# A change to a kernel

A Trainium2 kernel in raw Bass. Each change is traced through the code before it is run; then its result is given, and at the end why.

## The inputs

From the reference program:

~~~python
kernel_name = 'mk_rec_standalone_d1_rec_r8_88d6e7'
~~~

The reference program's inputs, by name, type and shape:

~~~text
r_visual: float32 [2048, 256]
r_user_id: int32 [2048]
r_hour: int32 [2048]
r_scale: float32 [2048, 1]
r_gender: int32 [2048]
r_age: int32 [2048]
r_attribute: int32 [2048]
L0_rec_user_emb: float32 [125000, 64]
L0_rec_hour_emb: float32 [24, 64]
L0_rec_gender_emb: float32 [2, 64]
L0_rec_age_emb: float32 [8, 64]
L0_rec_attr_emb: float32 [40, 64]
L0_rec_visu_w: float32 [64, 256]
L0_rec_visu_b: float32 [64]
L0_rec_fm_w: float32 [2, 125074]
L0_rec_fm_b: float32 [2]
L0_rec_w1: float32 [512, 384]
L0_rec_b1: float32 [512]
L0_rec_w2: float32 [512, 512]
L0_rec_b2: float32 [512]
L0_rec_w3: float32 [2, 512]
L0_rec_b3: float32 [2]
~~~

## The kernel

This version passes the check below. Parts that the changes do not touch are left out, as marked.

~~~python
import concourse.bass as bass
from concourse import mybir
from contextlib import ExitStack
P = 128
ROWS = 2048
GROUP = 256
TILES_PER_GROUP = GROUP // P
GROUPS = ROWS // GROUP
TILES = ROWS // P
EMB = 64
VIS = 256
HIDDEN = 512
HALF = HIDDEN // 2
KT = HIDDEN // P
FIELD_SIZES = (24, 2, 8, 40)
LOOKUP = sum(FIELD_SIZES)
BIAS_ROWS = 2
ROWS_A = LOOKUP + BIAS_ROWS
ROWS_B = LOOKUP - FIELD_SIZES[0]
USERS = 125000
VOCAB = USERS + LOOKUP
TAB_COLS = 2 * EMB + 4
SMALL = 4
REST_COLS = EMB + SMALL
FM_COLS = TAB_COLS + REST_COLS
ALONE = TILES - 2
FOLD_COLS = 2 * P
EARLY_COLS = FOLD_COLS + 3
VISW_COLS = 2 * EMB + 1
ADDED_TILES = 2
def rec_program(nc, visual, user_ids, lookup_inputs, scale_cols, user_emb, fm_user, hidden1_w, fold_w,
# ... lines 32 to 36 left out
    ALU = mybir.AluOpType
    ACT = mybir.ActivationFunctionType
    ctx = ExitStack()
    with ctx:
        def sb(name, shape, dt=fp32):
            return ctx.enter_context(nc.sbuf_tensor(name, shape, dt))
        def pb(name, shape, dt=fp32):
            return ctx.enter_context(nc.psum_tensor(name, shape, dt))
        def sem(name):
            return ctx.enter_context(nc.semaphore(name))
        def r(ap):
            return ap.bitcast(fp32r)
        ids = sb("ids", [P, TILES], i32)
        lookup_in = sb("lookup_in", [P, GROUPS, 2, GROUP], i32)
        scale_c = sb("scale_c", [P, TILES])
        vis_in = sb("vis_in", [P, GROUPS, 2, GROUP])
        early = sb("early", [P, EARLY_COLS])
        fold_t = early[:, 0:FOLD_COLS].rearrange("p (n r) -> p n r", n=2)
# ... lines 55 to 58 left out
        visw = visw_in[:, 0:2 * EMB].rearrange("p (k d) -> p k d", k=2)
        visb = visw_in[:, 2 * EMB:VISW_COLS]
        ident = sb("ident", [P, P])
        fold_bias = sb("fold_bias", [P, HIDDEN])
        w1_raw = sb("w1_raw", [P, HIDDEN])
# ... lines 64 to 67 left out
        b2_b = out_b[:, 0, :]
        w3_b = out_b[:, 1:3, :]
        warm = sb("warm", [P, HIDDEN], bf16)
        visw_both = sb("visw_both", [P, 2, P])
        visw_lo = visw_both[:, :, 0:EMB]
        visw_hi = visw_both[:, :, EMB:P]
        w1_hi = sb("w1_hi", [P, HIDDEN])
        w1_lo = sb("w1_lo", [P, HIDDEN])
        w2_hi = sb("w2_hi", [P, KT, HIDDEN])
        w2_lo = sb("w2_lo", [P, KT, HIDDEN])
        fold_hi = sb("fold_hi", [P, HIDDEN])
        fold_lo = sb("fold_lo", [P, HIDDEN])
        norm_sink = sb("norm_sink", [ROWS_A, 2, EMB])
        tab_all = sb("tab_all", [P, FM_COLS])
        id_neg = sb("id_neg", [P, 2, TILES])
        id_wrap = sb("id_wrap", [P, 2, TILES])
        emb_idx = sb("emb_idx", [P, TILES], i32)
        fm_idx = sb("fm_idx", [P, TILES], i32)
        user_rows = sb("user_rows", [P, TILES, EMB])
        fm_rows = sb("fm_rows", [P, TILES, 2])
        scale_signed = sb("scale_signed", [P, 2, GROUP])
        scale_part = sb("scale_part", [P, 2, GROUP])
        hot_scaled = sb("hot_scaled", [P, 2, GROUP])
        hot = sb("hot", [P, 2, GROUP])
        vis_hi = sb("vis_hi", [P, 2, 2, GROUP])
        vis_lo = sb("vis_lo", [P, 2, 2, GROUP])
        vis_rest = sb("vis_rest", [P, GROUP])
        xa_hi = sb("xa_hi", [P, 2, GROUP])
        xa_lo = sb("xa_lo", [P, 2, GROUP])
        h_hi = sb("h_hi", [P, 2, KT, GROUP])
        h_lo = sb("h_lo", [P, 2, KT, GROUP])
        face_scaled = sb("face_scaled", [P, 2, TILES_PER_GROUP, EMB])
        fm_sum = sb("fm_sum", [P, TILES, EMB])
        fm_small = sb("fm_small", [P, TILES, SMALL + REST_COLS])
        small = sb("small", [P, TILES, SMALL])
        fm_rest = sb("fm_rest", [P, TILES, EMB])
        fm_total = sb("fm_total", [P, TILES, EMB])
        norm_out = sb("norm_out", [P, TILES, EMB])
        total_out = sb("total_out", [P, TILES, EMB])
        sum_sq = sb("sum_sq", [P, TILES])
        user_norm = sb("user_norm", [P, TILES])
        scale2 = sb("scale2", [P, TILES])
        norms = sb("norms", [P, 4, TILES])
        base_lin = sb("base_lin", [P, TILES, 2])
        base = sb("base", [P, TILES, 2])
        hidden2 = sb("hidden2", [P, ADDED_TILES, HIDDEN])
        dot_sink = sb("dot_sink", [P, 4, HIDDEN])
        w3_diff = sb("w3_diff", [P, HIDDEN])
        mlp = sb("mlp", [P, TILES, 2])
        half_dots = sb("half_dots", [P, 2])
        last_base = sb("last_base", [P, 2])
        logits = sb("logits", [P, ALONE, 2])
        top = sb("top", [P, ALONE])
        shifted = sb("shifted", [P, ALONE, 2])
        expd = sb("expd", [P, TILES, 2])
# ... lines 123 to 127 left out
        ps_xa = pb("ps_xa", [P, 512])
        ps_h = [pb(f"ps_h{j}", [P, 2, GROUP]) for j in range(2)]
        ps_fm = pb("ps_fm", [P, 512])
        ps_l2 = [pb(f"ps_l2_{j}", [P, HIDDEN]) for j in range(4)]
# ... lines 132 to 151 left out
        tables_tanh = sem("tables_tanh")
        fold_done = sem("fold_done")
        fold_hi_done = sem("fold_hi_done")
        fold_lo_done = sem("fold_lo_done")
        w1_hi_done = sem("w1_hi_done")
        w1_lo_done = sem("w1_lo_done")
        w2_hi_done = [sem(f"w2_hi_done{k}") for k in range(KT)]
        w2_lo_done = [sem(f"w2_lo_done{k}") for k in range(KT)]
        tab_signed = sem("tab_signed")
        tab_done = sem("tab_done")
        warm_zeroed = sem("warm_zeroed")
        bias_zeroed = sem("bias_zeroed")
        fold_marked = sem("fold_marked")
        fold_seeded = sem("fold_seeded")
        dots_done = sem("dots_done")
        scale_rounded = sem("scale_rounded")
        scale_merged = sem("scale_merged")
        hots_ready = sem("hots_ready")
        plain_ready = sem("plain_ready")
        visw_hi_done = sem("visw_hi_done")
        visw_lo_done = sem("visw_lo_done")
        vis_hi_done = sem("vis_hi_done")
        vis_lo_done = sem("vis_lo_done")
        vis_ready = sem("vis_ready")
        vis_rest_done = sem("vis_rest_done")
        vis_summed = sem("vis_summed")
        xa_ready = sem("xa_ready")
        xa_hi_done = sem("xa_hi_done")
        xa_lo_done = sem("xa_lo_done")
        h_ready = sem("h_ready")
        first_ready = sem("first_ready")
        first_hi_done = sem("first_hi_done")
        first_lo_done = sem("first_lo_done")
        h_hi_done = sem("h_hi_done")
        h_lo_done = sem("h_lo_done")
        fm_ready = sem("fm_ready")
        fm_face_done = sem("fm_face_done")
        fm_taken = sem("fm_taken")
        l2_ready = sem("l2_ready")
        l2_seeded = sem("l2_seeded")
        user_norm_done = sem("user_norm_done")
        users_added = sem("users_added")
        totals_ready = sem("totals_ready")
        sum_sq_done = sem("sum_sq_done")
        half_done = sem("half_done")
        base_done = sem("base_done")
        logits_shifted = sem("logits_shifted")
        exp_done = sem("exp_done")
        early_logits = sem("early_logits")
        early_top = sem("early_top")
        early_sums = sem("early_sums")
        early_inv = sem("early_inv")
        alone_low = sem("alone_low")
        alone_exp = sem("alone_exp")
        probs_done = sem("probs_done")
        def tiles(g):
            return slice(g * TILES_PER_GROUP, (g + 1) * TILES_PER_GROUP)
        def codes(g):
            return lookup_in[:, g, 0, :]
        def scales(g):
            return lookup_in[:, g, 1, :].bitcast(fp32)
        def fold_bank(half):
            return (ps_fm, ps_l2[2])[half][:, 0:HALF]
        def xa_bank(g):
            return ps_fm if g == 1 else ps_xa
        def inputs_of(g):
            return xa_bank(g)[:, GROUP:2 * GROUP]
        def first_bank(m):
            return ps_h[m][:, 0, :] if m < 2 else ps_l2[3][:, (m - 2) * GROUP:(m - 1) * GROUP]
        def first_part(n):
            return (ps_h[n][:, 0, :], slice(n, n + 1)) if n < 2 else (ps_l2[3][:], slice(2, 4))
        def last_half(half):
            return ps_l2[(3, 0)[half]][:, half * HALF:(half + 1) * HALF]
        block = ctx.enter_context(nc.Block())
        @block.sync
        def _(sp):
            def group_in(g):
                sp.dma_start(vis_in[:, g], visual[:, g]).then_inc(visual_in[g], 16)
                sp.dma_start(lookup_in[:, g], lookup_inputs[:, g]).then_inc(lookups_in[g], 16)
            def w2_chunk(k):
                sp.dma_start(w2_raw[:, k, :], w2[:, k, :]).then_inc(w2_in[k], 16)
            sp.dma_start(ids[:], user_ids).then_inc(ids_in, 16)
            sp.dma_start(early[:], early_in_dram).then_inc(early_in, 16)
            sp.dma_start(fold_w_sb[:], fold_w).then_inc(fold_in, 16)
            sp.dma_start(visw_in[:], visu_w).then_inc(visw_in_done, 16)
            group_in(0)
            sp.dma_start(w1_raw[:], hidden1_w).then_inc(w1_in, 16)
            sp.dma_start(ident[:], identity).then_inc(ident_in, 16)
            sp.dma_start(vis_in[:, 1], visual[:, 1]).then_inc(visual_in[1], 16)
            w2_chunk(0)
            w2_chunk(1)
            w2_chunk(2)
            w2_chunk(3)
            sp.dma_start(lookup_in[:, 1], lookup_inputs[:, 1]).then_inc(lookups_in[1], 16)
# ... lines 246 to 255 left out
        def _(pool):
            def gather_users(lo, hi):
                for t in range(lo, hi):
                    nc.gpsimd.indirect_dma_start(
                        out=user_rows[:, t, :], out_offset=None, in_=user_emb,
                        in_offset=bass.IndirectOffsetOnAxis(ap=emb_idx[:, t:t + 1], axis=0),
                    ).then_inc(user_in[t // TILES_PER_GROUP], 16)
            nc.gpsimd.memset(fold_bias[:], 0.0).then_inc(bias_zeroed, 1)
            pool.wait_ge(emb_idx_ready, 1)
# ... lines 265 to 273 left out
            for g in range(GROUPS):
                pool.wait_ge(user_in[g], 16 * TILES_PER_GROUP)
                pool.wait_ge(fm_face_done, g + 1)
                nc.gpsimd.tensor_tensor(out=fm_rest[:, tiles(g), :], in0=fm_small[:, tiles(g), SMALL:SMALL + EMB],
                                        in1=user_rows[:, tiles(g), :], op=ALU.add).then_inc(users_added, 1)
                pool.wait_ge(users_added, g + 1)
                pool.wait_ge(fm_taken, g + 1)
                nc.gpsimd.tensor_tensor(out=fm_total[:, tiles(g), :], in0=fm_sum[:, tiles(g), :],
                                        in1=fm_rest[:, tiles(g), :], op=ALU.add).then_inc(totals_ready, 1)
            both = lambda x: x.rearrange("p (t a) -> p t a", a=1).to_broadcast([P, ALONE, 2])
            pool.wait_ge(dots_done, ALONE)
            pool.wait_ge(base_done, 1)
            nc.gpsimd.tensor_tensor(out=logits[:], in0=mlp[:, 0:ALONE, :], in1=base[:, 0:ALONE, :],
                                    op=ALU.add).then_inc(early_logits, 1)
            pool.wait_ge(early_top, 1)
            nc.gpsimd.tensor_tensor(out=shifted[:], in0=logits[:], in1=both(top[:]),
                                    op=ALU.subtract).then_inc(logits_shifted, 1)
            pool.wait_ge(exp_done, 1)
            nc.gpsimd.tensor_tensor(out=denom[:, 0:ALONE], in0=expd[:, 0:ALONE, 0], in1=expd[:, 0:ALONE, 1],
                                    op=ALU.add).then_inc(early_sums, 1)
            pool.wait_ge(early_inv, 1)
            nc.gpsimd.tensor_tensor(out=probs[:, 0:ALONE, :], in0=expd[:, 0:ALONE, :], in1=both(inv[:, 0:ALONE]),
                                    op=ALU.mult).then_inc(probs_done, 1)
        @block.scalar
        def _(act):
            def round_scale(g, parity):
                act.wait_ge(lookups_in[g], 16)
                if g >= 2:
                    act.wait_ge(scale_merged, g - 1)
                nc.scalar.activation(scale_signed[:, parity, :].bitcast(fp32r), scales(g), ACT.Copy,
                                     scale=sign_of).then_inc(scale_rounded, 1)
            def visual_hi(g, parity):
                act.wait_ge(visual_in[g], 16)
                nc.scalar.activation(r(vis_hi[:, parity, :, :]), vis_in[:, g], ACT.Copy).then_inc(vis_hi_done, 1)
            def projection_rest(g):
                act.wait_ge(vis_ready, g + 1)
                if g >= 1:
                    act.wait_ge(vis_summed, g)
                nc.scalar.activation(vis_rest[EMB:P, :], xa_bank(g)[0:EMB, 0:GROUP],
                                     ACT.Copy).then_inc(vis_rest_done, 1)
            def inputs_hi(g, parity):
                act.wait_ge(xa_ready, g + 1)
                act.wait_ge(vis_summed, g + 1)
                nc.scalar.activation(r(xa_hi[:, parity, :]), inputs_of(g), ACT.Identity,
                                     bias=visb).then_inc(xa_hi_done, 1)
            def fm_scale(g, parity):
                act.wait_ge(fm_ready, g + 1)
                ps = ps_fm[:, 0:TILES_PER_GROUP * FM_COLS].rearrange("p (t c) -> p t c", c=FM_COLS)
                nc.scalar.activation(fm_small[:, tiles(g), :], ps[:, :, 2 * EMB:FM_COLS], ACT.Copy)
                for t in range(TILES_PER_GROUP):
                    tile = g * TILES_PER_GROUP + t
                    last = nc.scalar.activation(face_scaled[:, parity, t, :], ps[:, t, 0:EMB], ACT.Copy,
                                                scale=scale_c[:, tile:tile + 1])
                last.then_inc(fm_face_done, 1)
            def user_norms(g):
                act.wait_ge(user_in[g], 16 * TILES_PER_GROUP)
                for t in range(g * TILES_PER_GROUP, (g + 1) * TILES_PER_GROUP):
                    last = nc.scalar.activation(norm_out[:, t, :], user_rows[:, t, :], ACT.Square,
                                                accum_out=user_norm[:, t:t + 1])
                last.then_inc(user_norm_done, 1)
            def total_norms(g):
                act.wait_ge(totals_ready, g + 1)
                for t in range(g * TILES_PER_GROUP, (g + 1) * TILES_PER_GROUP):
                    last = nc.scalar.activation(total_out[:, t, :], fm_total[:, t, :], ACT.Square,
                                                accum_out=sum_sq[:, t:t + 1])
                last.then_inc(sum_sq_done, 1)
            def hidden_hi(g, parity, j):
                act.wait_ge(h_ready, (g - 1) * 2 + j + 1)
                nc.scalar.activation(r(h_hi[:, parity, 2 * j:2 * j + 2, :]), ps_h[j][:],
                                     ACT.Relu).then_inc(h_hi_done, 1)
            def first_hi(n):
                bank, ks = first_part(n)
                act.wait_ge(first_ready, n + 1)
                nc.scalar.activation(r(h_hi[:, 0, ks, :]).rearrange("p k r -> p (k r)"), bank,
                                     ACT.Relu).then_inc(first_hi_done, 1)
            def seed(tile):
                if tile >= 4:
                    act.wait_ge(dots_done, tile - 3)
                elif tile == 2:
                    act.wait_ge(fold_lo_done, 2)
                else:
                    act.wait_ge(first_lo_done, 3)
                nc.scalar.activation(ps_l2[tile % 4][:], b2_b, ACT.Copy).then_inc(l2_seeded, 1)
            def fold_half_hi(half):
                act.wait_ge(fold_done, half + 1)
                hc = slice(half * HALF, (half + 1) * HALF)
                nc.scalar.activation(r(fold_hi[:, hc]), fold_bank(half), ACT.Copy).then_inc(fold_hi_done, 1)
            def w2_split(k):
                act.wait_ge(w2_in[k], 16)
                nc.scalar.activation(r(w2_hi[:, k, :]), w2_raw[:, k, :], ACT.Copy).then_inc(w2_hi_done[k], 1)
            act.wait_ge(bias_zeroed, 1)
            nc.scalar.dma_start(fold_bias[LOOKUP:LOOKUP + 1, :], bias1).then_inc(bias_in, 16)
            act.wait_ge(early_in, 16)
            nc.scalar.activation(fold_t[EMB:P, 0, :], fold_t[EMB:P, 0, :], ACT.Tanh)
            nc.scalar.activation(fold_t[:, 1, :], fold_t[:, 1, :], ACT.Tanh).then_inc(tables_tanh, 1)
            act.wait_ge(visw_in_done, 16)
            nc.scalar.activation(r(visw_hi), visw, ACT.Copy).then_inc(visw_hi_done, 1)
            fold_half_hi(0)
            visual_hi(0, 0)
            round_scale(0, 0)
            fold_half_hi(1)
            projection_rest(0)
            act.wait_ge(w1_in, 16)
            nc.scalar.activation(r(w1_hi[:]), w1_raw[:], ACT.Copy).then_inc(w1_hi_done, 1)
            visual_hi(1, 1)
            inputs_hi(0, 0)
# ... lines 380 to 388 left out
            inputs_hi(1, 1)
            act.wait_ge(tab_in, 16)
            nc.scalar.activation(tab[:, 0:EMB], tab[:, 0:EMB], ACT.Tanh).then_inc(act_step, 1)
            act.wait_ge(act_step, 1)
            nc.scalar.activation(norm_sink[:, 0, :], tab[0:ROWS_A, EMB:2 * EMB], ACT.Square,
                                 accum_out=tab[0:ROWS_A, 2 * EMB + 2:2 * EMB + 3])
            nc.scalar.activation(norm_sink[:, 1, :], tab[0:ROWS_A, 0:EMB], ACT.Square,
                                 accum_out=tab[0:ROWS_A, 2 * EMB + 3:2 * EMB + 4]).then_inc(act_step, 1)
            act.wait_ge(act_step, 2)
            nc.scalar.activation(r(tab_all[:, 0:TAB_COLS]), tab[:], ACT.Copy, scale=sign_of).then_inc(tab_signed, 1)
            visual_hi(2, 0)
            act.wait_ge(out_rows_in, 16)
            seed(2)
            hidden_hi(1, 1, 0)
# ... lines 403 to 407 left out
            for g in range(1, GROUPS - 2):
# ... lines 409 to 412 left out
                if g == 1:
                    act.wait_ge(scale_c_in, 16)
                    fm_scale(0, 0)
                else:
# ... lines 417 to 445 left out
            total_norms(GROUPS - 1)
            act.wait_ge(logits_shifted, 1)
            nc.scalar.activation(expd[:, 0:ALONE, :], shifted[:], ACT.Exp).then_inc(exp_done, 1)
            for n in range(2):
                act.wait_ge(alone_low, n + 1)
                nc.scalar.activation(expd[:, ALONE + n, :], negated[:, n, :], ACT.Exp, bias=lowest[:, n:n + 1],
                                     scale=-1.0, accum_out=denom[:, ALONE + n:ALONE + n + 1]).then_inc(alone_exp, 1)
        @block.vector
        def _(dve):
            linked = [0]
            def link(ins):
                linked[0] += 1
                ins.then_inc(dve_step, 1)
                dve.wait_ge(dve_step, linked[0])
            def merge_scale(g, parity):
                dve.wait_ge(scale_rounded, g + 1)
                nc.vector.scalar_tensor_tensor(out=scale_part[:, parity, :], in0=scales(g), scalar=rest_of,
                                               in1=scale_signed[:, parity, :], op0=ALU.mult,
                                               op1=ALU.add).then_inc(scale_merged, 1)
            def plain_hot(g, parity):
                nc.vector.tensor_scalar(r(hot[:, parity, :]), codes(g), code_of, None,
                                        ALU.is_equal).then_inc(plain_ready, 1)
            def scaled_hot(g, parity):
                dve.wait_ge(scale_merged, g + 1)
                nc.vector.scalar_tensor_tensor(out=r(hot_scaled[:, parity, :]), in0=codes(g), scalar=code_of,
                                               in1=scale_part[:, parity, :], op0=ALU.is_equal,
                                               op1=ALU.mult).then_inc(hots_ready, 1)
            def make_hots(g, parity):
                merge_scale(g, parity)
                plain_hot(g, parity)
                scaled_hot(g, parity)
            def visual_lo(g, parity):
                dve.wait_ge(vis_hi_done, g + 1)
                nc.vector.tensor_tensor(r(vis_lo[:, parity, :, :]), vis_in[:, g], vis_hi[:, parity, :, :],
                                        ALU.subtract).then_inc(vis_lo_done, 1)
            def sum_projection(g):
                dve.wait_ge(vis_rest_done, g + 1)
                nc.vector.tensor_tensor(out=inputs_of(g)[EMB:P, :], in0=xa_bank(g)[EMB:P, 0:GROUP],
                                        in1=vis_rest[EMB:P, :], op=ALU.add).then_inc(vis_summed, 1)
            def inputs_lo(g, parity):
                dve.wait_ge(xa_hi_done, g + 1)
                nc.vector.scalar_tensor_tensor(out=r(xa_lo[:, parity, :]), in0=inputs_of(g), scalar=visb,
                                               in1=xa_hi[:, parity, :], op0=ALU.add,
                                               op1=ALU.subtract).then_inc(xa_lo_done, 1)
            def hidden_lo(g, parity, j):
                dve.wait_ge(h_hi_done, (g - 1) * 2 + j + 1)
                nc.vector.scalar_tensor_tensor(out=r(h_lo[:, parity, 2 * j:2 * j + 2, :]), in0=ps_h[j][:],
                                               scalar=0.0, in1=h_hi[:, parity, 2 * j:2 * j + 2, :],
                                               op0=ALU.max, op1=ALU.subtract).then_inc(h_lo_done, 1)
            def first_lo(n):
                bank, ks = first_part(n)
                dve.wait_ge(first_hi_done, n + 1)
                nc.vector.scalar_tensor_tensor(out=r(h_lo[:, 0, ks, :]).rearrange("p k r -> p (k r)"), in0=bank,
                                               scalar=0.0, in1=h_hi[:, 0, ks, :].rearrange("p k r -> p (k r)"),
                                               op0=ALU.max, op1=ALU.subtract).then_inc(first_lo_done, 1)
            def fm_take(g, parity):
                dve.wait_ge(fm_face_done, g + 1)
                ps = ps_fm[:, 0:TILES_PER_GROUP * FM_COLS].rearrange("p (t c) -> p t c", c=FM_COLS)
                nc.vector.tensor_tensor(out=fm_sum[:, tiles(g), :], in0=ps[:, :, EMB:2 * EMB],
                                        in1=face_scaled[:, parity, :, :], op=ALU.add).then_inc(fm_taken, 1)
            def output_dots(tile):
                dve.wait_ge(l2_ready, tile + 1)
                rows = ps_l2[tile % 4][:]
                if tile < ADDED_TILES:
                    link(nc.vector.tensor_tensor(out=hidden2[:, tile, :], in0=rows, in1=b2_b, op=ALU.add))
                    rows = hidden2[:, tile, :]
                nc.vector.scalar_tensor_tensor(
                    out=dot_sink[:, tile % 4, :], in0=rows, scalar=0.0, in1=w3_diff[:], op0=ALU.max, op1=ALU.mult,
                    accum_out=mlp[:, tile, 0:1]).then_inc(dots_done, 1)
            def fold_half_lo(half):
                dve.wait_ge(fold_hi_done, half + 1)
                hc = slice(half * HALF, (half + 1) * HALF)
                nc.vector.tensor_tensor(r(fold_lo[:, hc]), fold_bank(half), fold_hi[:, hc],
                                        ALU.subtract).then_inc(fold_lo_done, 1)
            def w2_rest(k):
                dve.wait_ge(w2_hi_done[k], 1)
                nc.vector.tensor_tensor(r(w2_lo[:, k, :]), w2_raw[:, k, :], w2_hi[:, k, :],
                                        ALU.subtract).then_inc(w2_lo_done[k], 1)
            nc.vector.memset(warm[:], 0.0).then_inc(warm_zeroed, 1)
            nc.vector.memset(mlp[:], 0.0)
            nc.vector.memset(half_dots[:], 0.0)
            dve.wait_ge(ids_in, 16)
            for n, (size, idx, ready) in enumerate(((USERS, emb_idx, emb_idx_ready), (VOCAB, fm_idx, fm_idx_ready))):
                link(nc.vector.tensor_scalar(id_neg[:, n, :], ids[:], 0.0, float(size), ALU.is_lt, ALU.mult))
                link(nc.vector.tensor_tensor(id_wrap[:, n, :], id_neg[:, n, :], ids[:], ALU.add))
                nc.vector.tensor_scalar(idx[:], id_wrap[:, n, :], 0.0, float(size - 1), ALU.max,
                                        ALU.min).then_inc(ready, 1)
# ... lines 533 to 538 left out
            nc.vector.tensor_tensor(r(visw_lo), visw, visw_hi,
                                    ALU.subtract).then_inc(visw_lo_done, 1)
            fold_half_lo(0)
            visual_lo(0, 0)
# ... lines 543 to 546 left out
            dve.wait_ge(w1_hi_done, 1)
            nc.vector.tensor_tensor(r(w1_lo[:]), w1_raw[:], w1_hi[:], ALU.subtract).then_inc(w1_lo_done, 1)
            visual_lo(1, 1)
            inputs_lo(0, 0)
# ... lines 551 to 565 left out
            nc.vector.scalar_tensor_tensor(out=r(tab_all[:, 0:EMB]), in0=tab[:, 0:EMB], scalar=rest_of,
                                           in1=tab_all[:, 0:EMB], op0=ALU.mult, op1=ALU.add).then_inc(tab_done, 1)
            nc.vector.tensor_tensor(r(tab_all[:, TAB_COLS:FM_COLS]), tab[:, EMB:TAB_COLS],
                                    tab_all[:, EMB:TAB_COLS], ALU.subtract).then_inc(tab_done, 1)
            hidden_lo(1, 1, 0)
            hidden_lo(1, 1, 1)
# ... lines 572 to 610 left out
            link(nc.vector.tensor_tensor(small[:], fm_small[:, :, 0:SMALL],
                                         fm_small[:, :, SMALL + EMB:SMALL + REST_COLS], ALU.add))
            nc.vector.tensor_tensor(base_lin[:], small[:, :, 0:2], fm_rows[:], ALU.add)
            dve.wait_ge(user_norm_done, GROUPS)
            link(nc.vector.tensor_tensor(norms[:, 0, :], user_norm[:], small[:, :, 2], ALU.add))
            link(nc.vector.tensor_tensor(norms[:, 1, :], scale2[:], small[:, :, 3], ALU.mult))
            link(nc.vector.tensor_tensor(norms[:, 2, :], norms[:, 0, :], norms[:, 1, :], ALU.add))
            dve.wait_ge(sum_sq_done, GROUPS)
            link(nc.vector.tensor_tensor(norms[:, 3, :], sum_sq[:], norms[:, 2, :], ALU.subtract))
            for j in range(2):
                last = nc.vector.scalar_tensor_tensor(out=base[:, :, j], in0=norms[:, 3, :], scalar=0.5,
                                                      in1=base_lin[:, :, j], op0=ALU.mult, op1=ALU.add)
            last.then_inc(base_done, 1)
            output_dots(TILES - 3)
            def alone_shift(n, added):
                link(nc.vector.scalar_tensor_tensor(out=negated[:, n, :], in0=mlp[:, ALONE + n, :], scalar=-1.0,
                                                    in1=added, op0=ALU.mult, op1=ALU.subtract))
                nc.vector.tensor_tensor(lowest[:, n:n + 1], negated[:, n, 0:1], negated[:, n, 1:2],
                                        ALU.min).then_inc(alone_low, 1)
            def alone_probs(n):
                dve.wait_ge(alone_exp, n + 1)
                link(nc.vector.reciprocal(inv[:, ALONE + n:ALONE + n + 1], denom[:, ALONE + n:ALONE + n + 1]))
                nc.vector.tensor_scalar(probs[:, ALONE + n, :], expd[:, ALONE + n, :],
                                        inv[:, ALONE + n:ALONE + n + 1], None,
                                        ALU.mult).then_inc(probs_done, 1)
# ... lines 636 to 640 left out
            for half in range(2):
                hc = slice(half * HALF, (half + 1) * HALF)
                if half:
                    dve.wait_ge(early_sums, 1)
                    nc.vector.reciprocal(inv[:, 0:ALONE], denom[:, 0:ALONE]).then_inc(early_inv, 1)
                    dve.wait_ge(half_done, 1)
                    link(nc.vector.tensor_tensor(last_base[:], base[:, TILES - 1, :], half_dots[:], ALU.add))
                dve.wait_ge(l2_ready, TILES - 1 + half + 1)
                nc.vector.scalar_tensor_tensor(
                    out=dot_sink[:, 3, hc], in0=last_half(half), scalar=0.0, in1=w3_diff[:, hc],
                    op0=ALU.max, op1=ALU.mult,
                    accum_out=(mlp[:, TILES - 1, 0:1] if half else half_dots[:, 0:1])).then_inc(half_done, 1)
            dve.wait_ge(half_done, 2)
            alone_shift(1, last_base[:])
            alone_probs(0)
            alone_probs(1)
        @block.tensor
        def _(pe):
            def project_hi(g, parity):
                pe.wait_ge(vis_hi_done, g + 1)
                for k in range(2):
                    nc.tensor.matmul(xa_bank(g)[:, 0:GROUP], r(visw_both[:, k, :]), r(vis_hi[:, parity, k, :]),
                                     start=(k == 0), stop=False)
            def project_lo(g, parity):
                pe.wait_ge(vis_lo_done, g + 1)
                for k in range(2):
                    last = nc.tensor.matmul(xa_bank(g)[:, 0:GROUP], r(visw_both[:, k, :]), r(vis_lo[:, parity, k, :]),
                                            start=False, stop=(k == 1))
                last.then_inc(vis_ready, 1)
            def project(g, parity):
                project_hi(g, parity)
                project_lo(g, parity)
            def transpose_users(g):
                pe.wait_ge(user_in[g], 16 * TILES_PER_GROUP)
                pe.wait_ge(vis_rest_done, g + 1)
                for t in range(TILES_PER_GROUP):
                    last = nc.tensor.matmul(inputs_of(g)[0:EMB, t * P:(t + 1) * P],
                                            user_rows[:, g * TILES_PER_GROUP + t, :], ident[:],
                                            start=True, stop=True, is_transpose=True)
                last.then_inc(xa_ready, 1)
            def layer1_tables(m, parity, start=True):
                o = ps_h[m // 2][:, m % 2, :]
                mc = slice(m * P, (m + 1) * P)
                nc.tensor.matmul(o, r(fold_hi[:, mc]), r(hot_scaled[:, parity, :]), start=start, stop=False)
                nc.tensor.matmul(o, r(fold_lo[0:ROWS_A, mc]), r(hot_scaled[0:ROWS_A, parity, :]),
                                 start=False, stop=False)
            def layer1_hi(m, parity):
                o = ps_h[m // 2][:, m % 2, :]
                mc = slice(m * P, (m + 1) * P)
                nc.tensor.matmul(o, r(w1_hi[:, mc]), r(xa_hi[:, parity, :]), start=False, stop=False)
                nc.tensor.matmul(o, r(w1_lo[:, mc]), r(xa_hi[:, parity, :]), start=False, stop=False)
            def layer1_lo(m, parity, stop=True):
                last = nc.tensor.matmul(ps_h[m // 2][:, m % 2, :], r(w1_hi[:, m * P:(m + 1) * P]),
                                        r(xa_lo[:, parity, :]), start=False, stop=stop)
                if m % 2 == 1:
                    last.then_inc(h_ready, 1)
            def layer1(g, parity):
                pe.wait_ge(hots_ready, g + 1)
                pe.wait_ge(xa_lo_done, g + 1)
                for m in range(KT):
                    layer1_tables(m, parity)
                    layer1_hi(m, parity)
                    layer1_lo(m, parity)
            def lookups(g, parity):
                pe.wait_ge(plain_ready, g + 1)
                if g >= 1:
                    pe.wait_ge(fm_taken, g)
                for t in range(TILES_PER_GROUP):
                    o = ps_fm[:, t * FM_COLS:(t + 1) * FM_COLS]
                    h = r(hot[:, parity, t * P:(t + 1) * P])
                    last = nc.tensor.matmul(o, h, r(tab_all[:]), start=True, stop=True)
                last.then_inc(fm_ready, 1)
            def layer2(g, parity, t, users=None):
                tile = 2 * g + t
                if tile >= ADDED_TILES:
                    pe.wait_ge(l2_seeded, tile - ADDED_TILES + 1)
                o = ps_l2[tile % 4][:]
                tc = slice(t * P, (t + 1) * P)
                for k in range(KT):
                    if t == 0 and k % 2 == 0:
                        pe.wait_ge(h_lo_done, (g - 1) * 2 + k // 2 + 1)
                    hi = r(h_hi[:, parity, k, tc])
                    nc.tensor.matmul(o, hi, r(w2_hi[:, k, :]), start=(k == 0 and tile < ADDED_TILES), stop=False,
                                     skip_group_check=True)
                    nc.tensor.matmul(o, hi, r(w2_lo[:, k, :]), start=False, stop=False, skip_group_check=True)
                    last = nc.tensor.matmul(o, r(h_lo[:, parity, k, tc]), r(w2_hi[:, k, :]), start=False,
                                            stop=(k == KT - 1), skip_group_check=True)
                    if k == 0 and users is not None:
                        transpose_users(users)
                last.then_inc(l2_ready, 1)
            def first_layer2():
                for k in range(KT):
                    part = min(k, 2) + 1
                    pe.wait_ge(first_hi_done, part)
                    pe.wait_ge(w2_hi_done[k], 1)
                    for t in range(TILES_PER_GROUP):
                        nc.tensor.matmul(ps_l2[t][:], r(h_hi[:, 0, k, t * P:(t + 1) * P]), r(w2_hi[:, k, :]),
                                         start=(k == 0), stop=False)
                    pe.wait_ge(first_lo_done, part)
                    for t in range(TILES_PER_GROUP):
                        nc.tensor.matmul(ps_l2[t][:], r(h_lo[:, 0, k, t * P:(t + 1) * P]), r(w2_hi[:, k, :]),
                                         start=False, stop=False)
                transpose_users(1)
                for k in range(KT):
                    pe.wait_ge(w2_lo_done[k], 1)
                    for t in range(TILES_PER_GROUP):
                        last = nc.tensor.matmul(ps_l2[t][:], r(h_hi[:, 0, k, t * P:(t + 1) * P]), r(w2_lo[:, k, :]),
                                                start=False, stop=(k == KT - 1))
                        if k == KT - 1:
                            last.then_inc(l2_ready, 1)
            def last_layer2(half):
                pe.wait_ge(l2_seeded, TILES - ADDED_TILES + half)
                hc = slice(half * HALF, (half + 1) * HALF)
                tc = slice(P, 2 * P)
                o = last_half(half)
                for k in range(KT):
                    hi = r(h_hi[:, 1, k, tc])
                    nc.tensor.matmul(o, hi, r(w2_hi[:, k, hc]), start=False, stop=False, skip_group_check=True)
                    nc.tensor.matmul(o, hi, r(w2_lo[:, k, hc]), start=False, stop=False, skip_group_check=True)
                    last = nc.tensor.matmul(o, r(h_lo[:, 1, k, tc]), r(w2_hi[:, k, hc]), start=False,
                                            stop=(k == KT - 1), skip_group_check=True)
                last.then_inc(l2_ready, 1)
            def keep_warm(count, bank):
                for _ in range(count):
                    last = nc.tensor.matmul(bank, warm[:, 0:P], warm[:], start=True, stop=True)
                return last
            pe.wait_ge(warm_zeroed, 1)
            keep_warm(1, ps_fm[:])
            keep_warm(1, ps_l2[2][:]).then_inc(fold_marked, 1)
            keep_warm(8, ps_l2[3][:])
            pe.wait_ge(fold_seeded, 2)
            pe.wait_ge(tables_tanh, 1)
            pe.wait_ge(fold_in, 16)
            for half in range(2):
                hc = slice(half * HALF, (half + 1) * HALF)
                for n in range(2):
                    last = nc.tensor.matmul(fold_bank(half), fold_t[:, n, :], fold_w_sb[:, n, hc], start=False,
                                            stop=(n == 1), skip_group_check=True)
                last.then_inc(fold_done, 1)
            keep_warm(3, ps_l2[0][:])
            pe.wait_ge(visw_lo_done, 1)
            project(0, 0)
            keep_warm(2, ps_l2[0][:])
            pe.wait_ge(hots_ready, 1)
            for m in range(KT):
                pe.wait_ge(fold_lo_done, m // 2 + 1)
                nc.tensor.matmul(first_bank(m), r(fold_hi[:, m * P:(m + 1) * P]), r(hot_scaled[:, 0, :]),
                                 start=(m < 3), stop=False)
                nc.tensor.matmul(first_bank(m), r(fold_lo[0:ROWS_A, m * P:(m + 1) * P]),
                                 r(hot_scaled[0:ROWS_A, 0, :]), start=False, stop=False)
            pe.wait_ge(ident_in, 16)
            transpose_users(0)
            project_hi(1, 1)
            pe.wait_ge(w1_lo_done, 1)
            pe.wait_ge(xa_hi_done, 1)
            for m in range(2):
                nc.tensor.matmul(first_bank(m), r(w1_hi[:, m * P:(m + 1) * P]), r(xa_hi[:, 0, :]), start=False,
# ... lines 798 to 800 left out
            project_lo(1, 1)
            pe.wait_ge(xa_lo_done, 1)
            for m in range(KT):
                if m >= 2:
# ... lines 805 to 810 left out
                if m != 2:
                    last.then_inc(first_ready, 1)
            first_layer2()
            layer1(1, 1)
            project(2, 0)
            for g in range(1, GROUPS - 2):
                parity = g % 2
                layer2(g, parity, 0, users=(2 if g == 1 else None))
                if g == 1:
                    pe.wait_ge(tab_done, 2)
                    lookups(0, 0)
                else:
# ... lines 823 to 837 left out
def kernel(r_visual, r_user_id, r_hour, r_scale, r_gender, r_age, r_attribute, L0_rec_user_emb,
# ... lines 839 to 906 left out
    aps = [nc.dram_tensor(name, a.shape, mybir.dt.from_np(a.dtype), kind="ExternalInput").ap()
           for name, a in arrays.items()]
    out = nc.dram_tensor("out", (P, TILES, 2), mybir.dt.float32, kind="ExternalOutput").ap()
# ... lines 910 to 913 left out
~~~

## The check

Each version is built for the chip and then run in the instruction-level simulator with its race detector on. The run must end, and the outputs must be finite and agree with the reference within bounds. A version can fail by a data race, a semaphore race, a deadlock, NaN or inf, wrong values, a read of memory that it has not written, or a refusal by the build. The simulator fills memory that was never written with NaN and refuses most reads of bytes that still belong to an earlier tile. The race detector takes semaphore waits and drains, with what follows from them, as order. Queue order serves between TensorE's matmuls and transposes, except in the row-tile case below; on another engine it does not order a compute instruction's write after an earlier compute instruction's read, whatever the distance. It also counts as data races, when nothing orders them, two engines on one PSUM bank and 32-partition quadrant, reads included; two matmuls from different row tiles of one tiling mode into one bank and quadrant; and two Pool instructions in which different Q7 cores both read or both write the same 16 partitions, the cores being counted from each operand's start partition. A wait on an engine's compute instruction covers its earlier compute instructions. Most reads of SBUF or PSUM bytes last written under another tensor's name are refused, padding included.

## Change 1, to the kernel above

~~~diff
--- before.py
+++ after.py
@@ -92,6 +92,7 @@
         vis_hi = sb("vis_hi", [P, 2, 2, GROUP])
         vis_lo = sb("vis_lo", [P, 2, 2, GROUP])
         vis_rest = sb("vis_rest", [P, GROUP])
+        vis_sum = sb("vis_sum", [P, GROUP])
         xa_hi = sb("xa_hi", [P, 2, GROUP])
         xa_lo = sb("xa_lo", [P, 2, GROUP])
         h_hi = sb("h_hi", [P, 2, KT, GROUP])
@@ -176,6 +177,7 @@
         vis_rest_done = sem("vis_rest_done")
         vis_summed = sem("vis_summed")
         xa_ready = sem("xa_ready")
+        xa_vis_hi_done = sem("xa_vis_hi_done")
         xa_hi_done = sem("xa_hi_done")
         xa_lo_done = sem("xa_lo_done")
         h_ready = sem("h_ready")
@@ -214,8 +216,10 @@
             return (ps_fm, ps_l2[2])[half][:, 0:HALF]
         def xa_bank(g):
             return ps_fm if g == 1 else ps_xa
-        def inputs_of(g):
-            return xa_bank(g)[:, GROUP:2 * GROUP]
+        def users_of(g):
+            return xa_bank(g)[:, GROUP:GROUP + P]
+        def user_part(x, parity, t):
+            return x[0:EMB, parity, t * P:(t + 1) * P]
         def first_bank(m):
             return ps_h[m][:, 0, :] if m < 2 else ps_l2[3][:, (m - 2) * GROUP:(m - 1) * GROUP]
         def first_part(n):
@@ -312,10 +316,14 @@
                 nc.scalar.activation(vis_rest[EMB:P, :], xa_bank(g)[0:EMB, 0:GROUP],
                                      ACT.Copy).then_inc(vis_rest_done, 1)
             def inputs_hi(g, parity):
+                act.wait_ge(vis_summed, g + 1)
+                nc.scalar.activation(r(xa_hi[EMB:P, parity, :]), vis_sum[EMB:P, :], ACT.Identity,
+                                     bias=visb[EMB:P, :]).then_inc(xa_vis_hi_done, 1)
                 act.wait_ge(xa_ready, g + 1)
-                act.wait_ge(vis_summed, g + 1)
-                nc.scalar.activation(r(xa_hi[:, parity, :]), inputs_of(g), ACT.Identity,
-                                     bias=visb).then_inc(xa_hi_done, 1)
+                for t in range(TILES_PER_GROUP):
+                    last = nc.scalar.activation(r(user_part(xa_hi, parity, t)), users_of(g)[t * EMB:(t + 1) * EMB, :],
+                                                ACT.Copy)
+                last.then_inc(xa_hi_done, 1)
             def fm_scale(g, parity):
                 act.wait_ge(fm_ready, g + 1)
                 ps = ps_fm[:, 0:TILES_PER_GROUP * FM_COLS].rearrange("p (t c) -> p t c", c=FM_COLS)
@@ -480,13 +488,19 @@
                                         ALU.subtract).then_inc(vis_lo_done, 1)
             def sum_projection(g):
                 dve.wait_ge(vis_rest_done, g + 1)
-                nc.vector.tensor_tensor(out=inputs_of(g)[EMB:P, :], in0=xa_bank(g)[EMB:P, 0:GROUP],
+                nc.vector.tensor_tensor(out=vis_sum[EMB:P, :], in0=xa_bank(g)[EMB:P, 0:GROUP],
                                         in1=vis_rest[EMB:P, :], op=ALU.add).then_inc(vis_summed, 1)
             def inputs_lo(g, parity):
+                dve.wait_ge(xa_vis_hi_done, g + 1)
+                nc.vector.scalar_tensor_tensor(out=r(xa_lo[EMB:P, parity, :]), in0=vis_sum[EMB:P, :],
+                                               scalar=visb[EMB:P, :], in1=xa_hi[EMB:P, parity, :], op0=ALU.add,
+                                               op1=ALU.subtract)
                 dve.wait_ge(xa_hi_done, g + 1)
-                nc.vector.scalar_tensor_tensor(out=r(xa_lo[:, parity, :]), in0=inputs_of(g), scalar=visb,
-                                               in1=xa_hi[:, parity, :], op0=ALU.add,
-                                               op1=ALU.subtract).then_inc(xa_lo_done, 1)
+                for t in range(TILES_PER_GROUP):
+                    last = nc.vector.tensor_tensor(r(user_part(xa_lo, parity, t)),
+                                                   users_of(g)[t * EMB:(t + 1) * EMB, :],
+                                                   user_part(xa_hi, parity, t), ALU.subtract)
+                last.then_inc(xa_lo_done, 1)
             def hidden_lo(g, parity, j):
                 dve.wait_ge(h_hi_done, (g - 1) * 2 + j + 1)
                 nc.vector.scalar_tensor_tensor(out=r(h_lo[:, parity, 2 * j:2 * j + 2, :]), in0=ps_h[j][:],
@@ -672,12 +686,9 @@
                 project_lo(g, parity)
             def transpose_users(g):
                 pe.wait_ge(user_in[g], 16 * TILES_PER_GROUP)
-                pe.wait_ge(vis_rest_done, g + 1)
-                for t in range(TILES_PER_GROUP):
-                    last = nc.tensor.matmul(inputs_of(g)[0:EMB, t * P:(t + 1) * P],
-                                            user_rows[:, g * TILES_PER_GROUP + t, :], ident[:],
-                                            start=True, stop=True, is_transpose=True)
-                last.then_inc(xa_ready, 1)
+                pe.wait_ge(vis_summed, g + 1)
+                nc.tensor.matmul(users_of(g), user_rows[:, tiles(g), :].rearrange("p t d -> p (t d)"), ident[:],
+                                 start=True, stop=True, is_transpose=True).then_inc(xa_ready, 1)
             def layer1_tables(m, parity, start=True):
                 o = ps_h[m // 2][:, m % 2, :]
                 mc = slice(m * P, (m + 1) * P)
~~~

### Trace

**Step 1. The diff, hunk by hunk.**
- New SBUF tensor `vis_sum` [128, 256] fp32: one buffer, 1 KiB per partition.
- New semaphore `xa_vis_hi_done`.
- `inputs_of(g)` (columns 256:512) becomes `users_of(g)` (columns 256:384, all partitions). `user_part` selects partitions 0:64, a parity and 128 columns.
- `inputs_hi`: the visual half comes from `vis_sum` with a bias; the user half comes from PSUM in two copies without bias.
- `sum_projection`: the output moves from PSUM to `vis_sum[EMB:P]`.
- `inputs_lo`: one operation becomes three.
- `transpose_users`: one 128x128 transpose replaces two 128x64 ones, and the wait becomes `vis_summed`.

**Step 2. Transpose shapes.** `user_rows[:, tiles(g), :]` is [128, 2, 64]. The merge `p (t d)` is contiguous and gives [128, 128]. Transposed, output partition t*64+d and column p hold element d of row p of tile t. `users_of(g)[64:128, :]` is therefore tile 1, and it goes to `xa_hi[0:64, parity, 128:256]`. Tile 0 goes from partitions 0:64 to columns 0:128. These are the positions the old two transposes filled. fp32 in and fp32 PSUM out match; the output is 512 bytes inside one bank, bytes 1024 to 1536. `user_in[g]` is still awaited at 32, so both tiles' rows have landed.

**Step 3. Are the shifted operands legal?** ScalarE reads PSUM 64:128 and writes SBUF 0:64; it is a one-input copy like `projection_rest` in the other direction. For t=1 the VectorE subtraction has in0 at PSUM partition 64 and in1 at SBUF partition 0. The Trainium skill, on VectorE instructions without a wait, describes both the hang and the compiler's refusal in terms of two SBUF inputs with differing starts. Here only one input is in SBUF. In `inputs_lo`'s visual operation, `vis_sum`, `visb` and `xa_hi` all start at 64. `sum_projection` has its one SBUF input at 64. Each VectorE instruction has at most one PSUM tensor input. Nothing printed gives a refusal.

**Step 4. Is the bias lost on users?** The old Identity added `visb[0:64]` to the users; the new Copy adds nothing. The packing of `visw_in` is left out. The concatenated user embedding has no projection bias, so the old result agrees with the reference if those entries are zero. Both the high and low parts drop it consistently. The visual half keeps `visb[EMB:P, :]`, so values stand on that reading.

**Step 5. PSUM accumulation bits.** `start=True` now clears bits in all four quadrants of the bank, not two. Is a group open there? `project_lo(0,0)` finished with `stop` before `transpose_users(0)`. For g=1, `project_lo(1,1)` precedes `first_layer2`, hence `transpose_users(1)`. The clearing leaves data alone, and later `project_hi` and `lookups` start anew. Nothing is lost.

**Step 6. Bank conflicts.** The transpose now writes quadrants 2 and 3, where `sum_projection` reads. `pe.wait_ge(vis_summed, g + 1)` orders that read first; that DVE operation itself waited `vis_rest_done` g+1, so ACT's read of quadrants 0 and 1 is finished too. ACT then reads users after `xa_ready`, and DVE after `xa_hi_done`, so they are sequential. Next PE write of `ps_xa`: `project(2, 0)` follows `layer1(1, 1)`, which waits `xa_lo_done` 2. `lookups(0, 0)` in `ps_fm` stands behind the same wait, so group 1's users have been read. Only the last of the three `inputs_lo` operations increments, and a wait on it covers the earlier two.

**Step 7. Semaphore totals.** Per group, `xa_vis_hi_done`, `xa_hi_done`, `xa_lo_done`, `xa_ready` and `vis_summed` each gain one: values 1, 2 and 8 after groups 0, 1 and 7. Waits at g+1 match. Each has one incrementing engine.

**Step 8. Earlier write of `xa_hi`.** ACT writes the visual half after `vis_summed` g+1 without waiting for `xa_ready`. Can `layer1(0)` still be reading at g=2? `vis_summed` 3 follows `vis_rest_done` 3, then `vis_ready` 3, produced by `project(2, 0)`. PE issued that after all of `layer1(1,1)` and the first group's matmuls, and its matmuls complete in order. The old parity-0 readers are done. `xa_lo` is protected by the same chain plus `xa_vis_hi_done`.

**Step 9. `vis_sum` overwritten.** It has no parity. Before, groups 0 and 1 summed into different banks. Readers for g are ACT `inputs_hi(g)` and DVE `inputs_lo(g)`; the writer is `sum_projection(g + 1)`. The ACT reader is closed by `dve.wait_ge(xa_vis_hi_done, g + 1)` earlier on DVE. The DVE reader needs more, because queue order does not cover a write after an earlier read there. At g+1=2, the wait on `vis_rest_done` 3 reaches `project(2,0)` and thus `xa_lo_done` 2: ordered. For later groups, `ps_xa` reuse demands that same order, but the loop body is left out.

**Step 10. The g+1=1 case.** `sum_projection(1)` waits `vis_rest_done` 2, from `vis_ready` 2, from `project_lo(1, 1)`. PE issues that just before `pe.wait_ge(xa_lo_done, 1)`, so this chain alone does not include `inputs_lo(0, 0)`. Another chain exists: `first_ready` comes after the `xa_lo_done` wait, then `first_hi`, then `first_lo`. If either `projection_rest(1)` follows a `first_hi` on ACT, or `sum_projection(1)` follows a `first_lo` or a linked instruction on DVE, the order is present. ACT lines 380 to 388 and DVE lines 551 to 565 are left out. The place stays open; the printed lines neither close it nor show the race.

**Step 11. Deadlock from the stricter wait.** For `transpose_users(0)`, PE needs `vis_summed` 1. That needs `project(0,0)`, already issued, and `projection_rest(0)`, which ACT issues before waiting for `w1_in`. DVE must have `sum_projection(0)` before `inputs_lo(0,0)`, since the old `inputs_hi(0)` required it; the visible waits between depend on no transpose. For `transpose_users(1)`, DVE reaches `sum_projection(1)` before `inputs_lo(1)`. A cycle would need DVE to wait on `l2_ready` or another later PE result first; no printed line does. In the steady loop the PE and DVE order is partly unseen, so this rests there.

**Step 12. Unwritten data and space.** Only `vis_sum[EMB:P]` is read, and `sum_projection` writes all 256 columns first. All of `xa_hi` and `xa_lo` is covered: 64:128 by the visual operation, 0:64 by two halves. The 1 KiB growth is small, and the full total cannot be formed from the printed lines.

**Step 13. Weighing.** No certain fault was found. First in rank is the possible write-after-read race on single-buffered `vis_sum` at group 1; next is a possible cycle through the stricter PE wait. Both need particular unseen orders. The riskiest new PSUM access, the full-height transpose, is closed by `pe.wait_ge(vis_summed, g + 1)`. The forecast is a pass, with the `vis_sum` reuse as the main doubt.

Verdict before the run: it passes the check (chance of passing: 67 in 100).

### Result

The version passed the check.

## Why change 1 passed

A near version failed with a data race:

~~~text
PsumBankConflict: PSUM bank conflict (core 0): PE WRITE(ps_xa) and the earlier DVE READ(ps_xa) both use PSUM bank 0, partitions 64-95, and nothing orders them: the earlier instruction is DVE instruction #18 and engine PE is only synchronized with DVE instructions through #17.
Prior Instruction I-559 : DVE TensorTensor wait:S[vis_rest_done]>=1 out=[dt.float32@vis_sum_set+16384:[[256, 64], [1, 256]]] in=[dt.float32@ps_xa_set+32768:[[512, 64], [1, 256]], dt.float32@vis_rest_set+16384:[[256, 64], [1, 256]]] op=AluOpType.add  update:S[vis_summed]++1
[cut]
~~~

From that version to this one:

~~~diff
--- before.py
+++ after.py
@@ -687,5 +687,5 @@
             def transpose_users(g):
                 pe.wait_ge(user_in[g], 16 * TILES_PER_GROUP)
-                pe.wait_ge(vis_rest_done, g + 1)
+                pe.wait_ge(vis_summed, g + 1)
                 nc.tensor.matmul(users_of(g), user_rows[:, tiles(g), :].rearrange("p t d -> p (t d)"), ident[:],
                                  start=True, stop=True, is_transpose=True).then_inc(xa_ready, 1)
~~~

The most fragile place is the transpose in `transpose_users`. The old one wrote `inputs_of(g)[0:EMB, ...]`, partitions 0 to 63. The new one writes `users_of(g)`, all 128 partitions of the bank whose partitions 64 to 127 `sum_projection` reads through `xa_bank(g)[EMB:P, 0:GROUP]`. The columns differ, but the rule goes by bank and 32-partition quadrant; it stands in the check, the message and the Trainium skill's PSUM page.

The near version differs only in waiting for `vis_rest_done`. ScalarE increments that, so it covers ScalarE's read, while the VectorE sum starts on the same semaphore. Both may then use the bank at once. The message names this pair: the PE write to `ps_xa` and DVE I-559, which waits for `vis_rest_done>=1`, on partitions 64-95; PE is synchronized with DVE only through #17, and the read is #18.

`pe.wait_ge(vis_summed, g + 1)` waits for that read's own increment, and through its wait still covers ScalarE's read. In the kernel before the change the transpose's quadrants and those of the sum were disjoint. ScalarE and VectorE then take the users one after the other, by `xa_ready` and `xa_hi_done`. PE rewrites `ps_xa` in `project(2, 0)` only after `layer1(1, 1)` waited for `xa_lo_done`. No chip run is shown.

The trace in hindsight. The forecast was right. Step 6 decided it: it put the transpose in the quadrants that `sum_projection` reads and closed the pair with `pe.wait_ge(vis_summed, g + 1)`, the line missing in the near version. Step 4 guessed that the user half of `visb` is zero; the pass shows values within the bounds, no more. Steps 10 and 11 left the reuse of `vis_sum` at group 1 and a possible cycle to left-out lines; the pass settles both for the simulator, since neither a race nor a hang was reported. Step 9's later groups rested on the unseen loop body and are settled in the same way.

To carry over. When a TensorE write into PSUM is widened to more partitions, list every engine that touches the newly covered quadrants of that bank, at any column, and check that what TensorE waits for covers each of those accesses; here that is the last one's own semaphore, which through its wait covers ScalarE's read too, rather than the one that started it.
